# Scratch buffers of the first LayerNorm moved off the gather buffer, with the ones row of the value operand and its semaphore rearranged

A Trainium2 kernel in raw Bass, reviewed for correctness before it was run.

## The reference

~~~python
import numpy as np
import jax
import jax.numpy as jnp
def _softmax(x, axis=-1):
    return jax.nn.softmax(x, axis=axis)
def _gelu(x):
    return jax.nn.gelu(x, approximate=True)
def _silu(x):
    return jax.nn.silu(x)
def _sigmoid(x):
    return jax.nn.sigmoid(x)
def _layernorm(x, axis=-1, eps=1e-05):
    m = jnp.mean(x, axis=axis, keepdims=True)
    v = jnp.var(x, axis=axis, keepdims=True)
    return (x - m) / jnp.sqrt(v + eps)
def _scatter_add(tgt, idx, src, axis=0):
    return tgt.at[idx].add(src)
def _segment_sum(src, seg, n):
    return jax.ops.segment_sum(src, seg, n)
kernel_name = 'mk_metaformer_d1_conv_nchw128_r2_2fcd9e'
def setup_inputs(seed: int=0):
    np.random.seed(seed)
    _w = jnp.asarray
    def _rec_inputs():
        import jax
        import jax.numpy as jnp
        _gk = jax.random.key(seed)
        x = -0.0005207 + 1.001 * jax.random.normal(jax.random.fold_in(_gk, 1), (4, 64, 32, 32), jnp.float32)
        return x
    x = _rec_inputs()
    def _L0_conv_setup():
        import jax, jax.numpy as jnp
        import numpy as np
        BN_EPS = 1e-05
        def conv2d(x, w, b, s, p):
            out = jax.lax.conv_general_dilated(x, w, (s, s), [(p, p), (p, p)], dimension_numbers=('NCHW', 'OIHW', 'NCHW'))
            return out + b[None, :, None, None]
        def deform_conv2d(x, offset, mask, weight, s, p):
            B, C, H, W = x.shape
            O, _, k, _ = weight.shape
            T = k * k
            Ho, Wo = (offset.shape[2], offset.shape[3])
            off = offset.reshape(B, T, 2, Ho, Wo)
            ii = jnp.repeat(jnp.arange(k), k).astype(x.dtype)
            jj = jnp.tile(jnp.arange(k), k).astype(x.dtype)
            base_y = (jnp.arange(Ho) * s - p).astype(x.dtype)
            base_x = (jnp.arange(Wo) * s - p).astype(x.dtype)
            py = base_y[None, None, :, None] + ii[None, :, None, None] + off[:, :, 0]
            px = base_x[None, None, None, :] + jj[None, :, None, None] + off[:, :, 1]
            y0 = jnp.floor(py)
            x0 = jnp.floor(px)
            ly = py - y0
            lx = px - x0
            y0i = y0.astype(jnp.int32)
            x0i = x0.astype(jnp.int32)
            x_flat = x.reshape(B, C, H * W)
            def gather(yy, xx):
                valid = ((yy >= 0) & (yy < H) & (xx >= 0) & (xx < W)).astype(x.dtype)
                idx = jnp.clip(yy, 0, H - 1) * W + jnp.clip(xx, 0, W - 1)
                idx_f = jnp.broadcast_to(idx.reshape(B, 1, -1), (B, C, T * Ho * Wo))
                g = jnp.take_along_axis(x_flat, idx_f, axis=2).reshape(B, C, T, Ho, Wo)
                return g * valid[:, None]
            val = ((1 - ly) * (1 - lx))[:, None] * gather(y0i, x0i) + ((1 - ly) * lx)[:, None] * gather(y0i, x0i + 1) + (ly * (1 - lx))[:, None] * gather(y0i + 1, x0i) + (ly * lx)[:, None] * gather(y0i + 1, x0i + 1)
            val = val * mask[:, None]
            w_flat = weight.reshape(O, C, T)
            return jnp.einsum('bcthw,oct->bohw', val, w_flat)
        key = jax.random.key(seed)
        ks = jax.random.split(key, 8)
        B, C1, C2, H, W, k = (4, 64, 64, 32, 32, 3)
        fan_in = C1 * k * k
        return {'x': jax.random.normal(ks[0], (B, C1, H, W), jnp.float32), 'offset_w': 0.01 * jax.random.normal(ks[1], (2 * k * k, C1, k, k), jnp.float32), 'offset_b': jnp.zeros((2 * k * k,), jnp.float32), 'mask_w': 0.01 * jax.random.normal(ks[2], (k * k, C1, k, k), jnp.float32), 'mask_b': jnp.zeros((k * k,), jnp.float32), 'weight': jax.random.normal(ks[3], (C2, C1, k, k), jnp.float32) / np.sqrt(fan_in), 'bn_gamma': 0.5 + jax.random.uniform(ks[4], (C2,), jnp.float32), 'bn_beta': 0.1 * jax.random.normal(ks[5], (C2,), jnp.float32), 'bn_mean': 0.1 * jax.random.normal(ks[6], (C2,), jnp.float32), 'bn_var': 0.5 + jax.random.uniform(ks[7], (C2,), jnp.float32)}
    _L0_conv_all = _L0_conv_setup()
    _L0_conv_in = {k: v for k, v in _L0_conv_all.items() if k in ('offset_w', 'offset_b', 'mask_w', 'mask_b', 'weight', 'bn_gamma', 'bn_beta', 'bn_mean', 'bn_var')}
    del _L0_conv_all
    def _L0_ffn_setup():
        import jax, jax.numpy as jnp
        import numpy as np
        PADDED_SL = 4096
        TEMPERATURE = 1.0
        SIGMA_POW = 0.25
        def _stu_conv(phi, u, n):
            b, sl, d = u.shape
            sgn = jnp.where(jnp.arange(sl) % 2 == 0, 1.0, -1.0).astype(u.dtype)
            sgn3 = sgn[None, :, None]
            Vf = jnp.fft.rfft(phi, n=n, axis=0)
            Uf_p = jnp.fft.rfft(u, n=n, axis=1)
            Uf_m = jnp.fft.rfft(u * sgn3, n=n, axis=1)
            U_plus = jnp.fft.irfft(Vf[None, :, :, None] * Uf_p[:, :, None, :], n=n, axis=1)[:, :sl]
            U_minus = jnp.fft.irfft(Vf[None, :, :, None] * Uf_m[:, :, None, :], n=n, axis=1)[:, :sl]
            U_minus = U_minus * sgn[None, :, None, None]
            return (U_plus, U_minus)
        def _compute_spectral(u, sigma, phi, Mpp, Mpm):
            U_plus, U_minus = _stu_conv(phi, u, PADDED_SL)
            s = sigma ** SIGMA_POW
            out = jnp.einsum('btkd,k,kde->bte', U_plus, s, Mpp)
            out = out + jnp.einsum('btkd,k,kde->bte', U_minus, s, Mpm)
            return out
        def _compute_ar_u(Mu, u):
            sl = u.shape[1]
            out = jnp.zeros(u.shape[:2] + (Mu.shape[-1],), dtype=u.dtype)
            for i in range(Mu.shape[0]):
                ui = jnp.pad(u, ((0, 0), (i, 0), (0, 0)))[:, :sl]
                out = out + jnp.einsum('btd,de->bte', ui, Mu[i])
            return out
        def _stu(u, sigma, phi, Mu, Mpp, Mpm):
            return _compute_spectral(u, sigma, phi, Mpp, Mpm) + _compute_ar_u(Mu, u)
        key = jax.random.key(seed)
        ks = jax.random.split(key, 8)
        b, sl, d, K, k_u = (2, 2048, 64, 16, 3)
        x = jax.random.normal(ks[0], (b, sl, d), dtype=jnp.float32)
        sigma = jax.random.uniform(ks[1], (K,), dtype=jnp.float32, minval=0.001, maxval=1.0)
        phi = jax.random.normal(ks[2], (sl, K), dtype=jnp.float32) / np.sqrt(sl)
        M_u = jax.random.normal(ks[3], (4, k_u, d, d), dtype=jnp.float32) * 0.02
        M_phi_plus = jax.random.normal(ks[4], (4, K, d, d), dtype=jnp.float32) * 0.02
        M_phi_minus = jax.random.normal(ks[5], (4, K, d, d), dtype=jnp.float32) * 0.02
        log_weights = jnp.ones((4,), dtype=jnp.float32)
        u01 = jax.random.uniform(ks[6], (4,), dtype=jnp.float32, minval=1e-06, maxval=1.0 - 1e-06)
        gumbel = -jnp.log(-jnp.log(u01))
        return {'x': x, 'sigma': sigma, 'phi': phi, 'M_u': M_u, 'M_phi_plus': M_phi_plus, 'M_phi_minus': M_phi_minus, 'log_weights': log_weights, 'gumbel': gumbel}
    _L0_ffn_all = _L0_ffn_setup()
    _L0_ffn_in = {k: v for k, v in _L0_ffn_all.items() if k in ('sigma', 'phi', 'M_u', 'M_phi_plus', 'M_phi_minus', 'log_weights', 'gumbel')}
    del _L0_ffn_all
    return {'x': x, 'L0_conv_offset_w': _L0_conv_in['offset_w'], 'L0_conv_offset_b': _L0_conv_in['offset_b'], 'L0_conv_mask_w': _L0_conv_in['mask_w'], 'L0_conv_mask_b': _L0_conv_in['mask_b'], 'L0_conv_weight': _L0_conv_in['weight'], 'L0_conv_bn_gamma': _L0_conv_in['bn_gamma'], 'L0_conv_bn_beta': _L0_conv_in['bn_beta'], 'L0_conv_bn_mean': _L0_conv_in['bn_mean'], 'L0_conv_bn_var': _L0_conv_in['bn_var'], 'L0_ffn_sigma': _L0_ffn_in['sigma'], 'L0_ffn_phi': _L0_ffn_in['phi'], 'L0_ffn_M_u': _L0_ffn_in['M_u'], 'L0_ffn_M_phi_plus': _L0_ffn_in['M_phi_plus'], 'L0_ffn_M_phi_minus': _L0_ffn_in['M_phi_minus'], 'L0_ffn_log_weights': _L0_ffn_in['log_weights'], 'L0_ffn_gumbel': _L0_ffn_in['gumbel']}
def reference(x, L0_conv_offset_w, L0_conv_offset_b, L0_conv_mask_w, L0_conv_mask_b, L0_conv_weight, L0_conv_bn_gamma, L0_conv_bn_beta, L0_conv_bn_mean, L0_conv_bn_var, L0_ffn_sigma, L0_ffn_phi, L0_ffn_M_u, L0_ffn_M_phi_plus, L0_ffn_M_phi_minus, L0_ffn_log_weights, L0_ffn_gumbel):
    import jax
    import jax.numpy as jnp
    def _L0_conv_ref(x, offset_w, offset_b, mask_w, mask_b, weight, bn_gamma, bn_beta, bn_mean, bn_var):
        import jax, jax.numpy as jnp
        import numpy as np
        BN_EPS = 1e-05
        def conv2d(x, w, b, s, p):
            out = jax.lax.conv_general_dilated(x, w, (s, s), [(p, p), (p, p)], dimension_numbers=('NCHW', 'OIHW', 'NCHW'))
            return out + b[None, :, None, None]
        def deform_conv2d(x, offset, mask, weight, s, p):
            B, C, H, W = x.shape
            O, _, k, _ = weight.shape
            T = k * k
            Ho, Wo = (offset.shape[2], offset.shape[3])
            off = offset.reshape(B, T, 2, Ho, Wo)
            ii = jnp.repeat(jnp.arange(k), k).astype(x.dtype)
            jj = jnp.tile(jnp.arange(k), k).astype(x.dtype)
            base_y = (jnp.arange(Ho) * s - p).astype(x.dtype)
            base_x = (jnp.arange(Wo) * s - p).astype(x.dtype)
            py = base_y[None, None, :, None] + ii[None, :, None, None] + off[:, :, 0]
            px = base_x[None, None, None, :] + jj[None, :, None, None] + off[:, :, 1]
            y0 = jnp.floor(py)
            x0 = jnp.floor(px)
            ly = py - y0
            lx = px - x0
            y0i = y0.astype(jnp.int32)
            x0i = x0.astype(jnp.int32)
            x_flat = x.reshape(B, C, H * W)
            def gather(yy, xx):
                valid = ((yy >= 0) & (yy < H) & (xx >= 0) & (xx < W)).astype(x.dtype)
                idx = jnp.clip(yy, 0, H - 1) * W + jnp.clip(xx, 0, W - 1)
                idx_f = jnp.broadcast_to(idx.reshape(B, 1, -1), (B, C, T * Ho * Wo))
                g = jnp.take_along_axis(x_flat, idx_f, axis=2).reshape(B, C, T, Ho, Wo)
                return g * valid[:, None]
            val = ((1 - ly) * (1 - lx))[:, None] * gather(y0i, x0i) + ((1 - ly) * lx)[:, None] * gather(y0i, x0i + 1) + (ly * (1 - lx))[:, None] * gather(y0i + 1, x0i) + (ly * lx)[:, None] * gather(y0i + 1, x0i + 1)
            val = val * mask[:, None]
            w_flat = weight.reshape(O, C, T)
            return jnp.einsum('bcthw,oct->bohw', val, w_flat)
        s, p = (1, 1)
        offset = conv2d(x, offset_w, offset_b, s, p)
        mask = jax.nn.sigmoid(conv2d(x, mask_w, mask_b, s, p))
        out = deform_conv2d(x, offset, mask, weight, s, p)
        scale = bn_gamma / jnp.sqrt(bn_var + BN_EPS)
        out = (out - bn_mean[None, :, None, None]) * scale[None, :, None, None] + bn_beta[None, :, None, None]
        return out * jax.nn.sigmoid(out)
    def _L0_ffn_ref(x, sigma, phi, M_u, M_phi_plus, M_phi_minus, log_weights, gumbel):
        import jax, jax.numpy as jnp
        import numpy as np
        PADDED_SL = 4096
        TEMPERATURE = 1.0
        SIGMA_POW = 0.25
        def _stu_conv(phi, u, n):
            b, sl, d = u.shape
            sgn = jnp.where(jnp.arange(sl) % 2 == 0, 1.0, -1.0).astype(u.dtype)
            sgn3 = sgn[None, :, None]
            Vf = jnp.fft.rfft(phi, n=n, axis=0)
            Uf_p = jnp.fft.rfft(u, n=n, axis=1)
            Uf_m = jnp.fft.rfft(u * sgn3, n=n, axis=1)
            U_plus = jnp.fft.irfft(Vf[None, :, :, None] * Uf_p[:, :, None, :], n=n, axis=1)[:, :sl]
            U_minus = jnp.fft.irfft(Vf[None, :, :, None] * Uf_m[:, :, None, :], n=n, axis=1)[:, :sl]
            U_minus = U_minus * sgn[None, :, None, None]
            return (U_plus, U_minus)
        def _compute_spectral(u, sigma, phi, Mpp, Mpm):
            U_plus, U_minus = _stu_conv(phi, u, PADDED_SL)
            s = sigma ** SIGMA_POW
            out = jnp.einsum('btkd,k,kde->bte', U_plus, s, Mpp)
            out = out + jnp.einsum('btkd,k,kde->bte', U_minus, s, Mpm)
            return out
        def _compute_ar_u(Mu, u):
            sl = u.shape[1]
            out = jnp.zeros(u.shape[:2] + (Mu.shape[-1],), dtype=u.dtype)
            for i in range(Mu.shape[0]):
                ui = jnp.pad(u, ((0, 0), (i, 0), (0, 0)))[:, :sl]
                out = out + jnp.einsum('btd,de->bte', ui, Mu[i])
            return out
        def _stu(u, sigma, phi, Mu, Mpp, Mpm):
            return _compute_spectral(u, sigma, phi, Mpp, Mpm) + _compute_ar_u(Mu, u)
        T = x.shape[1]
        outs = []
        for i, frac in enumerate((1, 2, 4, 8)):
            xi = x[:, :T // frac]
            si = _stu(xi, sigma, phi, M_u[i], M_phi_plus[i], M_phi_minus[i])
            si = jnp.pad(si, ((0, 0), (0, T - si.shape[1]), (0, 0)))
            outs.append(si)
        y_soft = jax.nn.softmax((log_weights + gumbel) / TEMPERATURE)
        y_hard = jax.nn.one_hot(jnp.argmax(y_soft), 4, dtype=y_soft.dtype)
        weights = y_hard - jax.lax.stop_gradient(y_soft) + y_soft
        stacked = jnp.stack(outs, axis=-1)
        return jnp.sum(stacked * weights, axis=-1)
    def _gn(v, G=32, eps=1e-05):
        B_, C_, H_, W_ = v.shape
        g = v.reshape(B_, G, C_ // G, H_, W_)
        m = jnp.mean(g, axis=(2, 3, 4), keepdims=True)
        s = jnp.var(g, axis=(2, 3, 4), keepdims=True)
        return ((g - m) / jnp.sqrt(s + eps)).reshape(v.shape)
    def _ln_c(v, eps=1e-06):
        m = jnp.mean(v, axis=1, keepdims=True)
        s = jnp.var(v, axis=1, keepdims=True)
        return (v - m) / jnp.sqrt(s + eps)
    def _ln_t(v, eps=1e-05):
        m = jnp.mean(v, axis=-1, keepdims=True)
        s = jnp.var(v, axis=-1, keepdims=True)
        return (v - m) / jnp.sqrt(s + eps)
    def _to_tokens(v):
        B_, C_, H_, W_ = v.shape
        return v.reshape(B_, C_, H_ * W_).transpose(0, 2, 1)
    def _from_tokens(t, like):
        B_, C_, H_, W_ = like.shape
        return t.transpose(0, 2, 1).reshape(B_, C_, H_, W_)
    x = x + _L0_conv_ref(_ln_c(x), L0_conv_offset_w, L0_conv_offset_b, L0_conv_mask_w, L0_conv_mask_b, L0_conv_weight, L0_conv_bn_gamma, L0_conv_bn_beta, L0_conv_bn_mean, L0_conv_bn_var)
    t = _to_tokens(x)
    t = t + _L0_ffn_ref(_ln_t(t), L0_ffn_sigma, L0_ffn_phi, L0_ffn_M_u, L0_ffn_M_phi_plus, L0_ffn_M_phi_minus, L0_ffn_log_weights, L0_ffn_gumbel)
    x = _from_tokens(t, x)
    return x
_drawn_inputs = setup_inputs
def setup_inputs(seed=0):
    import zlib
    import numpy as np
    out = dict(_drawn_inputs(seed))
    spreads = {'L0_conv_offset_b': (0.0, 0.1), 'L0_ffn_log_weights': (1.0, 0.2)}
    factors = {}
    for name, (base, spread) in spreads.items():
        noise = np.random.default_rng([zlib.crc32(name.encode()), seed]).standard_normal(out[name].shape)
        drawn = base * np.exp(spread * noise) if base else spread * noise
        out[name] = jnp.asarray(drawn.astype(out[name].dtype))
    for name, factor in factors.items():
        out[name] = (out[name] * factor).astype(out[name].dtype)
    return out
~~~

## The kernel before

This version failed with a data race:

~~~text
RaceCondition: Single-core race (core 0)
WRITE(G) without proper synchronization with prior op WRITE(G) that updates gathered2 to 16, but this WRITE only waited on gathered2 >= 0. The prior op is SDMA packets on SWDGE queue 0 (qPoolDynamic) engines 0,1,2,3,4,5,6,7,8,9,10,11,12,13,14,15 (#18 on engine 0).
Prior Instruction I-201 :  PL DMACopy out=[dt.float32@G_set+4608:[[9216, 128], [1, 256]]] in=[dt.float32@corner_table0_set:[[256, 2178], [1, 256]], dt.int32@idx_set+18:[[72, 128], [1, 1]], R[Pool_last_index_199]] queue=qPoolDynamic mode=Copy oob_is_err=True cce_op=AluOpType.bypass single_packet=False ant_dge_precooked=False  update:S[gathered2]+=16
Current Instruction I-1284 : DVE TensorTensor wait:S[dve_step]>=73 out=[dt.float32@G_set+4608:[[9216, 128], [1, 1024]]] in=[dt.float32@G_set+6912:[[9216, 128], [1, 1024]], dt.float32@G_set+6912:[[9216, 128], [1, 1024]]] op=AluOpType.mult  update:S[dve_step]++1
~~~

Parts that the change does not touch are left out, as marked.

~~~python
import numpy as np
import concourse.bass as bass
from concourse import mybir
from contextlib import ExitStack
F32, F16, I32 = mybir.dt.float32, mybir.dt.float16, mybir.dt.int32
ALU, ACT, AX = mybir.AluOpType, mybir.ActivationFunctionType, mybir.AxisListType
P = 128
B, C, H, W = 4, 64, 32, 32
T = H * W
BP = B // 2
NJ = T // (2 * P)
NQ = BP * NJ
NR = 2 * NQ
BLK = 4
TAPS = 9
NOFF = 3 * TAPS
NCH = 32
ROW = 4 * C
SIDE = H + 1
PH, PW = H + 2, W + 2
K = 16
HALF = T // 2
BRANCHES = 4
HLEN = HALF + 2
HPAD = P + 2
HROW = HPAD + HALF + 2
START = 2
LN1_EPS, LN2_EPS, BN_EPS = 1e-6, 1e-5, 1e-5
U_SCALE = 32.0
PHI_SCALE = 256.0
SEGS = [(0, HALF // 8), (HALF // 8, HALF // 4), (HALF // 4, HALF // 2), (HALF // 2, HALF)]
RSQRT_SEED = float(0x5F3759DF)
TAP_HALVES = (range(0, 5), range(5, 9))
NCOL = P + 1
WARM_UP = 9
HOSTED_AT = ((3, 4, 5, 10), (11, 12, 13, 15))
def metaformer_kernel(nc, x, offset_w, offset_b, mask_w, mask_b, weight, gamma, beta, mean, var,
                      sigma, phi, m_u, m_plus, m_minus, log_weights, gumbel, ident_in, grid_in, first_row_in, out):
    ctx = ExitStack()
    with ctx:
        def sb(name, shape, dt=F32):
            return ctx.enter_context(nc.sbuf_tensor(name, shape, dt))
        def sem(name):
            return ctx.enter_context(nc.semaphore(name))
        def dram(name, shape, dt=F32):
            return nc.dram_tensor(name, shape, dt, kind="Internal").ap()
        def ap(a, offset, dims):
            return bass.AP(a.tensor, offset, dims)
        padded = dram("padded", [B, PH, PW, C])
        table = [dram(f"corner_table{i}", [2 * SIDE * SIDE, ROW]) for i in range(BP)]
        hankel = dram("filter_rows", [K, 4, HROW], F16)
        ident_swap = sb("ident_swap", [P, 3, P])
# ... lines 53 to 77 left out
        G = sb("G", [P, BLK, TAPS, ROW])
        V = sb("V", [P, 2, TAPS * C])
        vT = sb("vT", [P, 2, 5, P])
        y_chan = sb("y_chan", [P, P])
        expo = sb("expo", [P, 2, C])
# ... lines 83 to 104 left out
        m_raw = filt[:, late:late + 4096].rearrange("d (r m k e) -> d r m (k e)", r=BRANCHES, m=2, k=8)
        n_pad_flat = filt[:, late + 4096:late + 4096 + BP * PH * PW]
        n_pad = n_pad_flat.rearrange("c (b y x) -> c b y x", b=BP, y=PH)
        off_ch = filt[:, late + 6408:late + 7432].rearrange("n (b s) -> n b s", b=2)
        w_raw = filt[0:C, late + 7432:late + 8008]
        x_ch = mixw_flat[:, 0:BP * T].rearrange("c (b t) -> c b t", b=BP)
        x_rev = mixw_flat[:, BP * T:2 * BP * T].rearrange("c (b t) -> c b t", b=BP)
        w_off_dup = mixw_flat[0:NOFF, 4096:5248].rearrange("o (t h c) -> o t h c", t=TAPS, h=2)
        w_off_raw = mixw_flat[0:NOFF, 5248:5824]
        f_rows = mixw_flat[0:K, 5824:5824 + 2 * HROW].bitcast(F16).rearrange("k (p h c) -> k p h c", p=2, h=2)
        phi_sb = mixw_flat[:, 7112:7240].rearrange("s (j p k) -> s j p k", j=NJ, p=2)
        n_uT = sb("n_uT", [P, 2 * BP * (1 + HALF)])
        n_tok = n_uT[:, 0:NQ * 4 * C].rearrange("s (q b p c) -> s q b p c", q=NQ, b=2, p=2)
        uT = n_uT[:].rearrange("c (p b a) -> c p b a", p=2, b=BP)
        bank = [ctx.enter_context(nc.psum_tensor(f"bank{i}", [P, 512], F32)) for i in range(8)]
        conv_ps, acc_ps = bank[0:2], bank[2:4]
        val_ps, tail_ps, off_ps = bank[4:6], bank[6], bank[7]
        tok_ps = off_ps
        y_ps, y_chan_ps = tail_ps[:, 256:256 + 2 * C], tail_ps[:, 384:384 + P]
        s_x = [sem(f"s_x{i}") for i in range(BP)]
        s_ident, s_const, s_woff, s_w, s_bn, s_phi, s_mats, s_small = (
            sem(n) for n in ("s_ident", "s_const", "s_woff", "s_w", "s_bn", "s_phi", "s_mats", "s_small"))
        ones_ready = sem("ones_ready")
        zeroed, border_stored, padded_stored = sem("zeroed"), sem("border_stored"), [sem(f"padded_stored{i}") for i in range(BP)]
        table_stored = [sem(f"table_stored{i}") for i in range(BP)]
        x_reversed = sem("x_reversed")
        x_turned, x_copied, n_ready, n_turned, n_copied = (
            sem(n) for n in ("x_turned", "x_copied", "n_ready", "n_turned", "n_copied"))
        woff_ready, woff_turned, woff_copied = sem("woff_ready"), sem("woff_turned"), sem("woff_copied")
        w_ready, w_turned, w_copied = sem("w_ready"), sem("w_turned"), sem("w_copied")
# ... lines 135 to 155 left out
        N_SMALL = 3
        N_MATS = 5 * BRANCHES
# ... lines 158 to 164 left out
        def _(sp):
            sp.dma_start(ident_swap[:], ident_in).then_inc(s_ident, 16)
            for bp in range(BP):
                sp.dma_start(x_ch[:, bp, :], ap(x, bp * 2 * C * T, [[T, P], [1, T]])).then_inc(s_x[bp], 16)
            sp.dma_start(w_off_raw[0:2 * TAPS, :], ap(offset_w, 0, [[C * TAPS, 2 * TAPS], [1, C * TAPS]])).then_inc(s_woff, 16)
# ... lines 170 to 186 left out
            sp.wait_ge(border_stored, 16 * (2 * B + 2))
            def store_table(bp):
                sp.wait_ge(n_ready, bp + 1)
                for j in range(NJ):
                    for b2 in range(2):
                        b = 2 * bp + b2
                        dst = ap(padded, ((b * PH + 1 + H - 8 * (j + 1)) * PW + 1) * C, [[edge, 8], [2 * C, 16], [1, 2 * C]])
                        sp.dma_start(dst, n_tok[:, 4 * bp + j, b2].rearrange("s p c -> s (p c)")).then_inc(padded_stored[bp], 16)
                sp.wait_ge(padded_stored[bp], 16 * 2 * NJ)
                for b2 in range(2):
                    for cy in range(2):
                        sp.dma_start(ap(table[bp], b2 * SIDE * SIDE * ROW + cy * 2 * C, [[SIDE * ROW, SIDE], [ROW, SIDE], [1, 2 * C]]),
                                     ap(padded, ((2 * bp + b2) * PH + cy) * edge, [[edge, SIDE], [C, SIDE], [1, 2 * C]])
                                     ).then_inc(table_stored[bp], 16)
            def load_filters(ks):
                for k in ks:
                    sp.dma_start(filt_h[:, k].rearrange("s p h c -> s (p h) c"),
                                 ap(hankel, k * 4 * HROW + HPAD - 2 - (P - 1), [[1, P], [HROW, 4], [1, HLEN]])
                                 ).then_inc(filt_loaded[k], 16)
            store_table(0)
            sp.wait_ge(f_rows_ready, 1)
            sp.dma_start(ap(hankel, 0, [[4 * HROW, K], [1, 4 * HROW]]), f_rows.rearrange("k p h c -> k (p h c)")
                         ).then_inc(f_rows_stored, 16)
            sp.wait_ge(f_rows_stored, 16)
            load_filters(range(8))
            store_table(1)
            sp.wait_ge(mats_summed, 4 * BRANCHES)
            sp.wait_ge(off_turned, BP)
            sp.wait_ge(w_ready, 2)
            load_filters(range(8, K))
        @block.gpsimd
        def _(pool):
            pool.memset(zeros[:], 0.0).then_inc(zeroed, 1)
            pool.memset(n_pad_flat, 0.0)
            pool.memset(w_off[:], 0.0).then_inc(zeroed, 1)
            for bp in range(BP):
                pool.wait_ge(table_stored[bp], 16 * 4)
                for q in range(4 * bp, 4 * bp + 4):
                    pool.wait_ge(idx_ready, q + 1)
                    for k in range(BLK):
                        pool.wait_ge(v_ready[k % 2], START + 2 * q + k // 2 - 1)
                        pool.sem_inc(pool_marks, 1)
                        for tap in range(TAPS):
                            pool.indirect_dma_start(
                                G[:, k, tap, :], None, table[bp],
                                bass.IndirectOffsetOnAxis(ap=idx[:, q % 2, k, tap:tap + 1], axis=0)
                            ).then_inc(gathered[k], 16)
        @block.vector
        def _(dve):
            steps = [0]
            def link(ins):
                steps[0] += 1
                ins.then_inc(dve_step, 1)
                dve.wait_ge(dve_step, steps[0])
            def rsqrt(y, v, t):
                link(dve.tensor_scalar(t.bitcast(I32), v.bitcast(I32), 1, None, ALU.logical_shift_right))
                link(dve.tensor_scalar(y.bitcast(I32), t.bitcast(I32), -1.0, RSQRT_SEED, ALU.mult, ALU.add))
                for _ in range(3):
                    link(dve.scalar_tensor_tensor(t, y, -0.5, y, ALU.mult, ALU.mult))
                    link(dve.tensor_tensor(t, t, v, ALU.mult))
                    link(dve.scalar_tensor_tensor(y, t, 1.5, y, ALU.add, ALU.mult))
            for s in (*v_ready, y_used):
                dve.sem_inc(s, START)
            dve.memset(ones[:], 1.0).then_inc(ones_ready, 1)
            dve.memset(vT[C:C + 1, :, 4, :], 1.0)
            dve.memset(f_rows, 0.0)
            for bp in range(BP):
                dve.wait_ge(s_x[bp], 16)
                dve.tensor_copy(x_rev[:, bp, :], x_ch[:, bp, ::-1]).then_inc(x_reversed, 1)
            dve.wait_ge(s_woff, 32)
            raw = w_off_raw.rearrange("o (c t) -> o t c", t=TAPS)
            dve.tensor_copy(w_off_dup[:, :, 0, :], raw)
            dve.tensor_copy(w_off_dup[:, :, 1, :], raw).then_inc(woff_ready, 1)
            def normalise_pixels(bp):
                qs = slice(4 * bp, 4 * bp + 4)
                xs = x_tok[:, qs].rearrange("s q p b c -> s (q p b) c")
                ns = n_tok[:, qs, :, ::-1].rearrange("s q b p c -> s q p b c")
                tmp = G[:, 2 * bp, 0:4, :].rearrange("s t r -> s (t r)").rearrange("s (g c) -> s g c", c=C)
                cent = G[:, 2 * bp + 1, 0:4, :].rearrange("s t r -> s (t r)").rearrange("s (g c) -> s g c", c=C)
                dve.wait_ge(x_copied, 2 * (bp + 1))
                link(dve.tensor_reduce(stat[:, 0, :], xs, AX.X, ALU.add))
                link(dve.tensor_scalar(stat[:, 1, :], stat[:, 0, :], 1.0 / C, None, ALU.mult))
                link(dve.tensor_tensor(cent, xs, stat[:, 1, :].unsqueeze(2).broadcast_to([P, 16, C]), ALU.subtract))
                link(dve.tensor_tensor(tmp, cent, cent, ALU.mult))
                link(dve.tensor_reduce(stat[:, 2, :], tmp, AX.X, ALU.add))
                link(dve.tensor_scalar(stat[:, 3, :], stat[:, 2, :], 1.0 / C, LN1_EPS, ALU.mult, ALU.add))
                rsqrt(stat[:, 4, :], stat[:, 3, :], stat[:, 5, :])
                c5 = cent.rearrange("s (q p b) c -> s q p b c", q=4, p=2)
                r5 = stat[:, 4, :].rearrange("s (q p b) -> s q p b", q=4, p=2)
                for p in range(2):
                    last = dve.tensor_tensor(n_tok[:, qs, :, 1 - p, :], c5[:, :, p], r5[:, :, p].unsqueeze(3).broadcast_to([P, 4, 2, C]), ALU.mult)
                last.then_inc(n_ready, 1)
            def offsets(bp):
                dve.wait_ge(off_turned, bp + 1)
                for b2 in range(2):
                    dst = offs[:, 4 * bp:4 * bp + 4, b2::2, :].rearrange("s (g j) p n -> s g (j p) n", g=2)
                    src = off_ps[:, 256 * b2:256 * b2 + 256].rearrange("s (m g n) -> s g m n", m=4, g=2)
                    last = dve.tensor_tensor(dst, grid[:].rearrange("s (g m) n -> s g m n", g=2), src[:, :, :, 0:NOFF], ALU.subtract)
                last.then_inc(off_copied, 1)
                dve.wait_ge(off_copied, bp + 1)
            def masks(bp):
                m = mask[:, 4 * bp:4 * bp + 4].rearrange("s q k t -> s (q k t)")
                dve.wait_ge(mask_exp, bp + 1)
                link(dve.tensor_scalar(m, m, 1.0, None, ALU.add))
                link(dve.reciprocal(m, m))
            def positions(q, masks=None):
                slot = q % 2
                o, mk = offs[:, q], mask[:, q]
                pk = pos[:].rearrange("s k t a -> s k (t a)")
                link(dve.tensor_scalar(pk, o[:, :, 0:2 * TAPS], 0.0, float(H + 1), ALU.max, ALU.min))
                link(dve.tensor_copy(pos_i[:], pos[:]))
                link(dve.tensor_tensor(corner[:], pos_i[:], pos[:], ALU.is_gt))
                link(dve.tensor_tensor(corner[:], pos_i[:], corner[:], ALU.subtract))
                link(dve.tensor_scalar(corner[:], corner[:], float(H), None, ALU.min))
                dve.tensor_tensor(frac[:], pos[:], corner[:], ALU.subtract)
                link(dve.scalar_tensor_tensor(idx_f[:], corner[:, :, :, 0], float(SIDE), corner[:, :, :, 1], ALU.mult, ALU.add))
                dve.tensor_tensor(idx[:, slot], idx_f[:], first_row[:].unsqueeze(2).broadcast_to([P, BLK, TAPS]), ALU.add
                                  ).then_inc(idx_ready, 1)
                if masks:
                    masks()
                link(dve.tensor_scalar(anti[:], frac[:], -1.0, 1.0, ALU.mult, ALU.add))
                dve.tensor_tensor(my[:, 0], mk, anti[:, :, :, 0], ALU.mult)
                link(dve.tensor_tensor(my[:, 1], mk, frac[:, :, :, 0], ALU.mult))
                for cy in range(2):
                    dve.tensor_tensor(wts[:, slot, :, :, 2 * cy], my[:, cy], anti[:, :, :, 1], ALU.mult)
                    last = dve.tensor_tensor(wts[:, slot, :, :, 2 * cy + 1], my[:, cy], frac[:, :, :, 1], ALU.mult)
                link(last)
            def branch_logits():
                dve.wait_ge(s_small, 16 * N_SMALL)
                link(dve.tensor_tensor(br[:, 2, :], br[:, 0, :], br[:, 1, :], ALU.add))
                link(dve.tensor_reduce(br[:, 3, 0:1], br[:, 2, :], AX.X, ALU.max))
                dve.tensor_scalar(br[:, 4, :], br[:, 2, :], br[:, 3, 0:1], None, ALU.subtract).then_inc(br_ready, 1)
                for r in range(BRANCHES):
                    dve.memset(br[:, 8, r:r + 1], float(BRANCHES - r))
            def branch_weights():
                dve.wait_ge(br_exp, 1)
                link(dve.reciprocal(br[:, 3, 2:3], br[:, 3, 1:2]))
                link(dve.tensor_scalar(br[:, 6, :], br[:, 5, :], br[:, 3, 2:3], None, ALU.mult))
                link(dve.tensor_reduce(br[:, 3, 3:4], br[:, 6, :], AX.X, ALU.max))
                link(dve.scalar_tensor_tensor(br[:, 7, :], br[:, 6, :], br[:, 3, 3:4], br[:, 8, :], ALU.is_ge, ALU.mult))
                link(dve.tensor_reduce(br[:, 3, 0:1], br[:, 7, :], AX.X, ALU.max))
                link(dve.tensor_scalar(br[:, 7, :], br[:, 7, :], br[:, 3, 0:1], None, ALU.is_equal))
                link(dve.tensor_tensor(br[:, 7, :], br[:, 7, :], br[:, 6, :], ALU.subtract))
# ... lines 330 to 346 left out
            def main_weights():
                dve.wait_ge(s_bn, 16 * 6)
                bn = bn_row[C:C + 1]
                tmp = expo[C:C + 1]
                link(dve.tensor_scalar(bn[:, 3, :], bn[:, 3, :], BN_EPS, None, ALU.add))
                rsqrt(tmp[:, 0, :], bn[:, 3, :], tmp[:, 1, :])
                link(dve.tensor_tensor(bn[:, 0, :], bn[:, 0, :], tmp[:, 0, :], ALU.mult))
                link(dve.tensor_tensor(bn[:, 2, :], bn[:, 2, :], bn[:, 0, :], ALU.mult))
                dve.tensor_tensor(w_main[C:C + 1, 4, :], bn[:, 1, :], bn[:, 2, :], ALU.subtract).then_inc(w_ready, 1)
# ... lines 356 to 363 left out
                dve.wait_ge(phi_turned, 1)
                for par in range(2):
                    last = dve.tensor_reduce(f_max[:, 2 + par:3 + par], val_ps[par][0:K, :], AX.X, ALU.max, apply_absolute_value=True)
                link(last)
                link(dve.tensor_tensor(f_max[:, 0:1], f_max[:, 2:3], f_max[:, 3:4], ALU.max))
                link(dve.tensor_scalar(f_max[:, 0:1], f_max[:, 0:1], 1e-30, 1.0 / PHI_SCALE, ALU.max, ALU.mult))
                link(dve.reciprocal(f_max[:, 1:2], f_max[:, 0:1]))
                for par in range(2):
                    row = f_rows[:, par, :, HPAD:HPAD + HALF]
                    link(dve.tensor_scalar(row[:, 0, :], val_ps[par][0:K, :], f_max[:, 1:2], None, ALU.mult))
                    last = dve.scalar_tensor_tensor(row[:, 1, :], val_ps[par][0:K, :], f_max[:, 1:2], row[:, 0, :], ALU.mult, ALU.subtract)
                last.then_inc(f_rows_ready, 1)
                link(dve.reciprocal(f_max[:, 2:3], f_max[:, 1:2]))
                dve.tensor_scalar(f_diag[:], ident[0:K, 0:K], f_max[:, 2:3], None, ALU.mult).then_inc(diag_ready, 1)
            def weigh(q, p, b2):
                k = 2 * p + b2
                dve.wait_ge(gathered[k], 16 * TAPS * (q + 1))
                g = G[:, k].rearrange("s t (n c) -> s (t n) c", c=C)
                w = wts[:, q % 2, k].rearrange("s t n -> s (t n)").unsqueeze(2).broadcast_to([P, 4 * TAPS, C])
                link(dve.tensor_tensor(g, g, w, ALU.mult))
                link(dve.tensor_tensor(G[:, k, :, 0:2 * C], G[:, k, :, 0:2 * C], G[:, k, :, 2 * C:4 * C], ALU.add))
                if b2 == 0:
                    dve.wait_ge(val_turned, START + 2 * q + p)
                dve.tensor_tensor(V[:, b2].rearrange("s (t c) -> s t c", c=C), G[:, k, :, 0:C], G[:, k, :, C:2 * C], ALU.add
                                  ).then_inc(v_ready[b2], 1)
            def activate(q, p):
                r = 2 * q + p
                x2 = x_tok[:, q, p]
                dve.wait_ge(y_exp, r + 1)
                link(dve.tensor_scalar(expo[:], expo[:], 1.0, None, ALU.add))
                link(dve.reciprocal(sil[:], expo[:]))
                dve.tensor_tensor(sil[:], y_ps.rearrange("s (b c) -> s b c", b=2), sil[:], ALU.mult).then_inc(y_used, 1)
                dve.wait_ge(y_used, START + r + 1)
                link(dve.tensor_tensor(x2, x2, sil[:], ALU.add))
            def normalise(q, p):
                r = 2 * q + p
                x2 = x_tok[:, q, p]
                hi, lo = u_hi[:, q, :, p], u_lo[:, q, :, p]
                u = u_tok[:].rearrange("s (b c) -> s b c", b=2)
                link(dve.tensor_reduce(st2[:, 0, :], x2, AX.X, ALU.add))
                link(dve.tensor_scalar(st2[:, 1, :], st2[:, 0, :], 1.0 / C, None, ALU.mult))
                link(dve.tensor_tensor(cen[:], x2, st2[:, 1, :].unsqueeze(2).broadcast_to([P, 2, C]), ALU.subtract))
                link(dve.tensor_tensor(sq[:], cen[:], cen[:], ALU.mult))
                link(dve.tensor_reduce(st2[:, 2, :], sq[:], AX.X, ALU.add))
                link(dve.tensor_scalar(st2[:, 3, :], st2[:, 2, :], 1.0 / C, LN2_EPS, ALU.mult, ALU.add))
                rsqrt(st2[:, 4, :], st2[:, 3, :], st2[:, 5, :])
                dve.wait_ge(u_turned, START + r)
                link(dve.tensor_tensor(u, cen[:],
                                       st2[:, 4, :].unsqueeze(2).broadcast_to([P, 2, C]), ALU.mult))
                link(dve.tensor_scalar(hi, u, U_SCALE, None, ALU.mult))
                dve.scalar_tensor_tensor(lo, u, U_SCALE, hi, ALU.mult, ALU.subtract).then_inc(u_ready, 1)
            def finish(q, p):
                activate(q, p)
                normalise(q, p)
            dve.wait_ge(s_const, 64)
            link(dve.tensor_tensor(grid[:], grid[:], off_bias[:].unsqueeze(1).broadcast_to([P, 8, NOFF]), ALU.subtract))
            normalise_pixels(0)
            branch_logits()
            filter_rows()
            spectrum_scales()
            offsets(0)
            positions(0, lambda: masks(0))
            branch_weights()
            normalise_pixels(1)
            main_weights()
            weigh(0, 0, 0)
            offsets(1)
            positions(1)
            weigh(0, 0, 1)
            dve.wait_ge(n_turned, 4)
            dve.wait_ge(padded_stored[1], 16 * 2 * NJ)
            dve.memset(uT[:, :, :, 0:1], 0.0).then_inc(uT_zeroed, 1)
            weigh(0, 1, 0)
            dve.wait_ge(f_scale_ready, 1)
            dve.scalar_tensor_tensor(f_scale[:], off_ps[:, 0:K], 1.0 / U_SCALE, sig[:, 3, :], ALU.mult, ALU.mult
                                     ).then_inc(f_scale_done, 1)
            finish(0, 0)
            weigh(0, 1, 1)
            masks(1)
            weigh(1, 0, 0)
            finish(0, 1)
            weigh(1, 0, 1)
            for q in range(1, NQ):
                if q + 1 < NQ:
                    positions(q + 1)
                weigh(q, 1, 0)
                finish(q, 0)
                weigh(q, 1, 1)
                if q + 1 < NQ:
                    weigh(q + 1, 0, 0)
                finish(q, 1)
                if q + 1 < NQ:
                    weigh(q + 1, 0, 1)
        @block.scalar
        def _(act):
            for i, v in enumerate((sigma, log_weights, gumbel)):
                dst = sig[:, 0, :] if i == 0 else br[:, i - 1, :]
                act.dma_start(dst, ap(v, 0, [[0, P], [1, K if i == 0 else BRANCHES]])).then_inc(s_small, 16)
            act.dma_start(w_raw, ap(weight, 0, [[C * TAPS, C], [1, C * TAPS]])).then_inc(s_w, 16)
            for i, v in enumerate((gamma, var)):
                act.dma_start(bn_col[:, i:i + 1], ap(v, 0, [[1, C], [1, 1]])).then_inc(s_bn, 16)
            for i, v in enumerate((gamma, beta, mean, var)):
                act.dma_start(bn_row[C:C + 1, i, :], ap(v, 0, [[C, 1], [1, C]])).then_inc(s_bn, 16)
            for s in (u_copied, *conv_copied):
                act.sem_inc(s, START)
            act.wait_ge(ones_ready, 1)
            act.activation(f_max[:, 0:1], ones[:, 0:1], ACT.Exp)
            for g in range(4):
                bp, jj = divmod(g, 2)
                act.wait_ge(x_turned, g + 1)
                act.copy(x_tok[:, 4 * bp + 2 * jj:4 * bp + 2 * jj + 2].rearrange("s q p b c -> s (q p b c)"),
                         bank[g][:]).then_inc(x_copied, 1)
            act.wait_ge(woff_turned, 1)
            act.wait_ge(zeroed, 2)
            act.copy(w_off[:, :, 0:NOFF], bank[6][:, 0:TAPS * NOFF].rearrange("c (t n) -> c t n", t=TAPS)).then_inc(woff_copied, 1)
            load_matrices(act, 1, m_minus)
            for r in range(BRANCHES):
                act.dma_start(mu_raw[:, r, :].rearrange("d (i e) -> d i e", i=3),
                              ap(m_u, r * 3 * C * C, [[C, C], [C * C, 3], [1, C]])).then_inc(s_mats, 16)
            def lay_out_normalised(bp):
                for jj in range(2):
                    act.wait_ge(n_turned, 2 * bp + jj + 1)
                    for p in range(2):
                        last = act.copy(n_pad[:, bp, 17 - 16 * jj:33 - 16 * jj, 2 - p:2 - p + W - 1:2],
                                        bank[2 + jj][:, 256 * p:256 * p + 256].rearrange("c (y x) -> c y x", x=16))
                    last.then_inc(n_copied, 1)
            def lay_out_offsets(bp):
                act.wait_ge(off_done, bp + 1)
                if bp:
# ... lines 493 to 517 left out
            def copy_values(r):
                act.wait_ge(val_turned, START + r + 1)
                for b2 in range(2):
                    act.copy(vT[:, b2, 0:4, :], val_ps[b2][:].rearrange("k (m s) -> k m s", m=4))
                act.copy(vT[0:C, :, 4, :], tail_ps[0:C, 0:256].rearrange("k (b s) -> k b s", b=2)).then_inc(val_copied, 1)
            def copy_convolved(r):
                act.wait_ge(y_convolved, r + 1)
# ... lines 525 to 585 left out
        def _(pe):
# ... lines 587 to 611 left out
            def turn_normalised(bp):
                pe.wait_ge(n_ready, bp + 1)
                pe.wait_ge(x_copied, 4)
                if bp:
# ... lines 616 to 652 left out
                            src = 256 * (1 - p) + P * (1 - j2)
                            last = pe.matmul(off_ps[:, col:col + 64], off_ch[:, b2, src:src + P], fold, start=True, stop=True)
                last.then_inc(off_turned, 1)
            pe.wait_ge(woff_copied, 1)
            keep_warm(WARM_UP)
            turn_normalised(0)
            keep_warm(1)
            convolve_offsets(0)
            turn_offsets(0)
            pe.wait_ge(w_diag_ready, 1)
            pe.wait_ge(s_mats, 16 * N_MATS)
            for r in range(BRANCHES):
                for p in range(2):
                    for kh in range(2):
                        rows = slice(C * kh, C * kh + C)
                        b = 2 * p + kh
                        if r:
                            pe.wait_ge(mats_ready, 4 * (r - 1) + b + 1)
                        pe.matmul(bank[b][:], w_diag[rows, r, 0, :], m_raw[rows, r, 0],
                                  start=(r == 0), stop=False, skip_group_check=True)
                        pe.matmul(bank[b][:], w_diag[rows, r, 1 + p, :], m_raw[rows, r, 1],
                                  start=False, stop=(r == BRANCHES - 1), skip_group_check=True).then_inc(mats_summed, 1)
                if r:
                    pe.wait_ge(mu_ready, r)
                pe.matmul(bank[6][:, 0:3 * C], w_diag[0:C, r, 0, :], mu_raw[:, r, :], start=(r == 0),
                          stop=(r == BRANCHES - 1), skip_group_check=True).then_inc(mu_summed, 1)
            turn_normalised(1)
            convolve_offsets(1)
            turn_offsets(1)
            pe.wait_ge(w_ready, 2)
            pe.wait_ge(mu_ready, BRANCHES)
            for m in range(5):
                rows = min(P, (TAPS - 2 * m) * C)
                last = pe.transpose(bank[6][0:rows, C * m:C * m + C], w_scaled[:, P * m:P * m + rows], ident[0:C, 0:C])
            last.then_inc(w_turned, 1)
            pe.wait_ge(diag_ready, 1)
            pe.wait_ge(off_copied, BP)
            pe.matmul(off_ps[:, 0:K], ones[:], f_diag[:], start=True, stop=True).then_inc(f_scale_ready, 1)
            def turn_values(r):
                for b2 in range(2):
                    pe.wait_ge(v_ready[b2], START + r + 1)
                pe.wait_ge(y_used, START + r)
                for b2 in range(2):
                    for m in range(4):
                        pe.transpose(val_ps[b2][:, P * m:P * m + P], V[:, b2, P * m:P * m + P], ident)
                    last = pe.transpose(tail_ps[0:C, P * b2:P * b2 + P], V[:, b2, 4 * P:4 * P + C], ident)
                last.then_inc(val_turned, 1)
            def convolve_values(r):
                pe.wait_ge(val_copied, r + 1)
                pe.sem_inc(pe_marks, 1)
                for m in range(5):
                    rows = min(P, (TAPS - 2 * m) * C + 1)
                    for b2 in range(2):
                        last = pe.matmul(y_chan_ps[C * b2:C * b2 + C, :], w_main[0:rows, m, :], vT[0:rows, b2, m, :],
                                         start=(m == 0), stop=(m == 4))
                last.then_inc(y_convolved, 1)
            def turn_convolved(r):
                pe.wait_ge(y_copied, r + 1)
                pe.transpose(y_ps, y_chan[:], ident).then_inc(y_done, 1)
            def turn_tokens(r):
                pe.wait_ge(u_ready, r + 1)
                pe.wait_ge(u_copied, START + r)
                pe.matmul(tok_ps[:, 0:P], u_tok[:], swap, start=True, stop=True).then_inc(u_turned, 1)
            pe.wait_ge(w_copied, 1)
            pe.wait_ge(f_scale_done, 1)
            for r in range(2):
                turn_values(r)
                convolve_values(r)
                turn_convolved(r)
                turn_tokens(r)
            for n in range(NQ):
                bp, j = divmod(n, NJ)
                seg0, nseg = unit_ranges(j)
                acc = acc_ps[n % 2]
                ranges = [(s, max(SEGS[s][0], P * j) - P * j, min(SEGS[s][1], P * j + P) - P * j)
                          for s in range(seg0, seg0 + nseg)]
                def convolve(k):
                    if n == 0:
                        pe.wait_ge(filt_loaded[k], 16)
                    for b2 in range(2):
                        pe.wait_ge(conv_copied[b2], START + K * n + k)
                        if j == 0:
                            for e, (u, part) in enumerate(((u_hi, 0), (u_hi, 1), (u_lo, 0))):
                                for src in range(2):
                                    h = filt_h[:, k, src, part, 2 - src:2 - src + P]
                                    h = bass.AP(h.tensor, h.offset, [h.ap[0], [(1, -1)[src] * 2 * HLEN + src, 2], [1, P]])
                                    last = pe.matmul(conv_ps[b2][C * src:C * src + C, 0:2 * P].rearrange("c (p a) -> c p a", p=2),
                                                     u[:, NJ * bp, b2, src], h, start=(e == 0), stop=(e == 2))
                            last.then_inc(conv_done[b2], 1)
                            continue
                        for j2 in range(j + 1):
                            c0 = 1 + P * (j - j2)
                            for e, (u, part) in enumerate(((u_hi, 0), (u_hi, 1), (u_lo, 0))):
                                h = filt_h[:, k, :, part, c0:c0 + NCOL]
                                last = pe.matmul(conv_ps[b2][:, 0:2 * NCOL].rearrange("c (t a) -> c t a", t=2),
                                                 u[:, NJ * bp + j2, b2].rearrange("s p c -> s (p c)"), h,
                                                 start=(j2 == 0 and e == 0), stop=(j2 == j and e == 2))
                        last.then_inc(conv_done[b2], 1)
                def mix(k):
                    for b2 in range(2):
                        pe.wait_ge(conv_copied[b2], START + K * n + k + 1)
                    pe.sem_inc(pe_marks, 1)
                    for s, a0, a1 in ranges:
                        for p in range(2):
                            for b2 in range(2):
                                last = pe.matmul(acc[C * b2:C * b2 + C, P * p + a0:P * p + a1], mixw[:, s, p, C * k:C * k + C],
                                                 u_conv[:, k % 2, b2, p, a0:a1], start=False, stop=False,
                                                 skip_group_check=True)
                    return last
                if n >= 2:
                    pe.wait_ge(out_copied, n - 1)
                pe.wait_ge(u_copied, START + 2 * n + 2)
                for p in range(2):
                    pe.matmul(acc[:, P * p:P * p + P], x_tok[:, n, p].rearrange("s b c -> s (b c)"), swap,
                              start=p == 0, stop=False, skip_group_check=True)
                for lag in range(3):
                    (src, shift), (src1, shift1) = [((p - lag) % 2, (p - lag) // 2) for p in range(2)]
                    for s, a0, a1 in ranges:
                        for b2 in range(2):
                            half = slice(C * b2, C * b2 + C)
                            u = uT[half, src, bp, 1 + P * j + shift + a0:1 + P * j + shift + a1]
                            u = bass.AP(u.tensor, u.offset, [u.ap[0], [(src1 - src) * BP * (1 + HALF) + shift1 - shift, 2], u.ap[-1]])
                            pe.matmul(acc[half, 0:2 * P].rearrange("e (p a) -> e p a", p=2)[:, :, a0:a1], mu[half, s, lag, :], u,
                                      start=False, stop=False, skip_group_check=True)
                for k in range(K):
                    convolve(k)
                    if k:
                        mix(k - 1)
                    if n == NQ - 1:
# ... lines 782 to 796 left out
_INS = ['x', 'L0_conv_offset_w', 'L0_conv_offset_b', 'L0_conv_mask_w', 'L0_conv_mask_b', 'L0_conv_weight',
        'L0_conv_bn_gamma', 'L0_conv_bn_beta', 'L0_conv_bn_mean', 'L0_conv_bn_var', 'L0_ffn_sigma', 'L0_ffn_phi',
        'L0_ffn_M_u', 'L0_ffn_M_phi_plus', 'L0_ffn_M_phi_minus', 'L0_ffn_log_weights', 'L0_ffn_gumbel']
def constants():
# ... lines 801 to 808 left out
    return {"ident": np.stack([np.eye(P), np.eye(P)[::-1], np.tile(np.eye(C), (2, 2))], 1).astype(np.float32), "grid": grid, "first_row": np.tile(first, (P, 1))}
def kernel(**inputs):
# ... lines 811 to 816 left out
    for name, a in [(n, inputs[n]) for n in _INS] + list(constants().items()):
        a = _np.ascontiguousarray(a)
        arrays[f"in_{name}_dram"] = a
        args.append(nc.dram_tensor(f"in_{name}_dram", a.shape, _mybir.dt.from_np(a.dtype), kind="ExternalInput").ap())
    args.append(nc.dram_tensor("out_0_dram", (B, C, H, W), _mybir.dt.float32, kind="ExternalOutput").ap())
# ... lines 822 to 825 left out
~~~

## The change

The first LayerNorm used slices of `G` as scratch. In its second half this collided with corner gathers that were already landing in `G`. The new version puts the squares in `V` and the centred pixels in `vT`, neither of which is used until the first `weigh`. Because `cent` now covers part of the ones row in `vT`, that row is set after `normalise_pixels(1)`, and a second count of `ones_ready` announces it to the tensor engine.

~~~diff
--- before.py
+++ after.py
@@ -247,9 +247,8 @@
                     link(dve.scalar_tensor_tensor(y, t, 1.5, y, ALU.add, ALU.mult))
             for s in (*v_ready, y_used):
                 dve.sem_inc(s, START)
             dve.memset(ones[:], 1.0).then_inc(ones_ready, 1)
-            dve.memset(vT[C:C + 1, :, 4, :], 1.0)
             dve.memset(f_rows, 0.0)
             for bp in range(BP):
                 dve.wait_ge(s_x[bp], 16)
                 dve.tensor_copy(x_rev[:, bp, :], x_ch[:, bp, ::-1]).then_inc(x_reversed, 1)
@@ -260,10 +259,10 @@
             def normalise_pixels(bp):
                 qs = slice(4 * bp, 4 * bp + 4)
                 xs = x_tok[:, qs].rearrange("s q p b c -> s (q p b) c")
                 ns = n_tok[:, qs, :, ::-1].rearrange("s q b p c -> s q p b c")
-                tmp = G[:, 2 * bp, 0:4, :].rearrange("s t r -> s (t r)").rearrange("s (g c) -> s g c", c=C)
-                cent = G[:, 2 * bp + 1, 0:4, :].rearrange("s t r -> s (t r)").rearrange("s (g c) -> s g c", c=C)
+                tmp = V[:].rearrange("s b n -> s (b n)")[:, 0:16 * C].rearrange("s (g c) -> s g c", c=C)
+                cent = vT[:].rearrange("s b m n -> s (b m n)")[:, 0:16 * C].rearrange("s (g c) -> s g c", c=C)
                 dve.wait_ge(x_copied, 2 * (bp + 1))
                 link(dve.tensor_reduce(stat[:, 0, :], xs, AX.X, ALU.add))
                 link(dve.tensor_scalar(stat[:, 1, :], stat[:, 0, :], 1.0 / C, None, ALU.mult))
                 link(dve.tensor_tensor(cent, xs, stat[:, 1, :].unsqueeze(2).broadcast_to([P, 16, C]), ALU.subtract))
@@ -424,8 +423,10 @@
             offsets(0)
             positions(0, lambda: masks(0))
             branch_weights()
             normalise_pixels(1)
+            dve.wait_ge(n_ready, BP)
+            dve.memset(vT[C:C + 1, :, 4, :], 1.0).then_inc(ones_ready, 1)
             main_weights()
             weigh(0, 0, 0)
             offsets(1)
             positions(1)
@@ -713,8 +714,9 @@
                 pe.wait_ge(u_ready, r + 1)
                 pe.wait_ge(u_copied, START + r)
                 pe.matmul(tok_ps[:, 0:P], u_tok[:], swap, start=True, stop=True).then_inc(u_turned, 1)
             pe.wait_ge(w_copied, 1)
+            pe.wait_ge(ones_ready, 2)
             pe.wait_ge(f_scale_done, 1)
             for r in range(2):
                 turn_values(r)
                 convolve_values(r)
~~~

## The check

The check is the build for the chip, then a run in the instruction-level simulator with its race detector on. The run must end, and the outputs must be finite and agree with the reference within bounds. The ways it can end:

A. it passes
B. a data race: two accesses to the same memory (SBUF, PSUM or DRAM) that nothing orders, a PSUM bank conflict among them
C. a semaphore race: a wait that different increments can meet, or an increment or clear that is not ordered with a wait and can change what the wait sees
D. deadlock or hang: instructions wait on each other for ever, whether the build finds the cycle, the simulator stops, or the run times out
E. NaN or inf turns up in an output or on the way
F. wrong values: finite, but they differ from the reference by more than the check allows
G. a read of memory that was never written or still holds another tile's data, or an access out of bounds
H. the build refuses the kernel: no space, an operand or instruction that the hardware rules do not allow, or a check of the builder such as low-precision accumulation
I. the chip stops the program with an error

## The review, before the run

**Reported race.** `tmp` and `cent` no longer touch `G`, so its writers are only the gathers and `weigh`. Reuse of `G[:, k]` is gated by `v_ready[k % 2] >= START + 2*q + k//2 - 1`. For q=1, k=0 that is 3, reached by `weigh(0,0,0)`. Safe.

**Sizes.** `V` has 2·576 = 1152 elements per partition and `vT` has 2·5·128 = 1280. Both hold 16·64 = 1024. Every element is written before it is read.

**`V` reuse.** The write and the reduce of `tmp` are both linked, so the first `weigh` write comes after them. Safe.

**`vT` reuse.**
- `cent` covers columns 0..1023, which includes the b=0 ones row at 512..639.
- The last readers of `cent` are the two `n_tok` multiplies, and the second one increments `n_ready`.
- `dve.wait_ge(n_ready, BP)` therefore orders the memset after them.
- ACT's `copy_values` comes later through `v_ready`, the PE transposes and `val_turned`. Its block-4 write covers partitions 0..63 only, so it is disjoint from partition 64.

**`ones_ready`.** Both increments come from the vector engine in program order. ACT waits for 1 and PE waits for 2. Neither wait is ambiguous.

**`idx` and `wts` slots.** `positions(2)` reuses slot 0 after `weigh(0,1,1)`, so all q=0 gathers have landed. Safe.

**`n_tok` under `uT`.** The memset waits for `n_turned` 4 and `padded_stored[1]` 128. SP issues those stores only after waiting for `padded_stored[0]`. Safe.

The old run stopped at `dve_step` 73, so everything after that point is unproven. The remaining start-up handshake has to be followed with numbers.

Vector engine order after `positions(1)`:
1. `weigh(0, 0, 1)`.
2. The `uT` memset.
3. `weigh(0, 1, 0)`.
4. `dve.wait_ge(f_scale_ready, 1)`, then the `f_scale` op with `.then_inc(f_scale_done, 1)`.

Inside `weigh(0, 1, 0)`, b2 is 0, so it executes `dve.wait_ge(val_turned, START + 2 * q + p)`, which is 2 + 0 + 1 = 3. The `START` offset accounts for 2 of these. `copy_values(0)` also uses `START + r + 1` = 3 to mean that the first transposes are done. The third count can only come from `turn_values(0)`. That requirement is real, because `V[:, 0]` has a single slot and is still the operand of round 0.

PE order:
1. The matmul that increments `f_scale_ready`.
2. `pe.wait_ge(w_copied, 1)`.
3. `pe.wait_ge(ones_ready, 2)`.
4. `pe.wait_ge(f_scale_done, 1)`.
5. `turn_values(0)`, whose last transpose increments `val_turned`.

So PE needs `f_scale_done` before `turn_values(0)`. The vector engine produces `f_scale_done` only after `weigh(0, 1, 0)`, and `weigh(0, 1, 0)` needs `turn_values(0)`. This is a two-engine cycle. No other increment of either semaphore is visible, and each engine runs its stream in order.

The wait protects `off_ps`, which `turn_tokens` reuses as `tok_ps`, so nothing before `turn_tokens(0)` needs it. Placed before the loop, it also blocks the transposes. The change leaves both lines alone, and the earlier race stopped the run before they were reached.

Either of two edits would break the cycle. The `f_scale` op can go before `weigh(0, 1, 0)`, where `f_scale_ready` needs only `offsets(1)`. Alternatively, the PE wait can move into the first `turn_tokens`.

Remaining doubts are the omitted lines: the exact initial count of `val_turned`, the bank reuse in `turn_normalised(1)`, and any alias of `V` or `vT`. A race there could be raised before the stall.

Least trusted place: `pe.wait_ge(f_scale_done, 1)` against `weigh(0, 1, 0)`.

A 0.09, B 0.10, C 0.02, D 0.73, E 0.01, F 0.02, G 0.01, H 0.01, I 0.01

Forecast: D

## The result

The version deadlocked.

~~~text
DeadlockException: Deadlock detected!
simulate(): machine quiescent with 21 timeline(s) still parked — deadlock:
  core 0 I-1423: parked on SemWait { wait: SyncWait { sync_type: semaphore, id: 160, ant_name: Some("val_turned"), wait_mode: sem_ge_imm, wait_value: Some(3), wait_reg: None }, receive_overhead_ns: 7 }
  core 0 I-1425: parked on DeviceAcquire { device: Engine { engine: DVE, component: WAIT_STAGE }, role: OTHER, parts: DeviceParts { mask: 65535, mode: 0 } }
  core 0 I-1427: parked on DeviceAcquire { device: Engine { engine: DVE, component: WAIT_STAGE }, role: OTHER, parts: DeviceParts { mask: 65535, mode: 0 } }
  core 0 I-1429: parked on DeviceAcquire { device: Engine { engine: DVE, component: WAIT_STAGE }, role: OTHER, parts: DeviceParts { mask: 65535, mode: 0 } }
  core 0 I-1431: parked on DeviceAcquire { device: Engine { engine: DVE, component: WAIT_STAGE }, role: OTHER, parts: DeviceParts { mask: 65535, mode: 0 } }
  core 0 I-1433: parked on DeviceAcquire { device: Engine { engine: DVE, component: WAIT_STAGE }, role: OTHER, parts: DeviceParts { mask: 65535, mode: 0 } }
  core 0 I-1435: parked on DeviceAcquire { device: Engine { engine: DVE, component: WAIT_STAGE }, role: OTHER, parts: DeviceParts { mask: 65535, mode: 0 } }
  core 0 I-1437: parked on DeviceAcquire { device: Engine { engine: DVE, component: WAIT_STAGE }, role: OTHER, parts: DeviceParts { mask: 65535, mode: 0 } }
  core 0 I-1439: parked on DeviceAcquire { device: Engine { engine: DVE, component: WAIT_STAGE }, role: OTHER, parts: DeviceParts { mask: 65535, mode: 0 } }
  core 0 I-1447: parked on DeviceAcquire { device: Engine { engine: DVE, component: ISSUE_QUEUE }, role: OTHER, parts: DeviceParts { mask: 65535, mode: 0 } }
  core 0 I-2655: parked on SemWait { wait: SyncWait { sync_type: semaphore, id: 160, ant_name: Some("val_turned"), wait_mode: sem_ge_imm, wait_value: Some(3), wait_reg: None }, receive_overhead_ns: 8 }
  core 0 I-2656: parked on DeviceAcquire { device: Engine { engine: Activation, component: WAIT_STAGE }, role: OTHER, parts: DeviceParts { mask: 65535, mode: 0 } }
  core 0 I-2657: parked on DeviceAcquire { device: Engine { engine: Activation, component: WAIT_STAGE }, role: OTHER, parts: DeviceParts { mask: 65535, mode: 0 } }
  core 0 I-2659: parked on DeviceAcquire { device: Engine { engine: Activation, component: WAIT_STAGE }, role: OTHER, parts: DeviceParts { mask: 65535, mode: 0 } }
  core 0 I-2661: parked on DeviceAcquire { device: Engine { engine: Activation, component: WAIT_STAGE }, r
~~~

## The repair

A later version passed the same check. Against the failing version:

~~~diff
--- before.py
+++ after.py
@@ -428,22 +428,22 @@
             dve.memset(vT[C:C + 1, :, 4, :], 1.0).then_inc(ones_ready, 1)
             main_weights()
             weigh(0, 0, 0)
             offsets(1)
             positions(1)
             weigh(0, 0, 1)
             dve.wait_ge(n_turned, 4)
             dve.wait_ge(padded_stored[1], 16 * 2 * NJ)
             dve.memset(uT[:, :, :, 0:1], 0.0).then_inc(uT_zeroed, 1)
-            weigh(0, 1, 0)
             dve.wait_ge(f_scale_ready, 1)
             dve.scalar_tensor_tensor(f_scale[:], off_ps[:, 0:K], 1.0 / U_SCALE, sig[:, 3, :], ALU.mult, ALU.mult
                                      ).then_inc(f_scale_done, 1)
+            weigh(0, 1, 0)
             finish(0, 0)
             weigh(0, 1, 1)
             masks(1)
             weigh(1, 0, 0)
             finish(0, 1)
             weigh(1, 0, 1)
             for q in range(1, NQ):
                 if q + 1 < NQ:
                     positions(q + 1)
~~~

## Which parts matter

Each of these was run through the same check:

- only the part of the repair at lines 437 to 437 (from `weigh(0, 1, 0)`) of the failing version: deadlocked, as before
- only the part of the repair at lines 441 to 441 (from `finish(0, 0)`) of the failing version: deadlocked, as before

## Why

The fault is a cycle between the vector engine and PE. It is made of lines that the change does not touch.

Vector engine order after `positions(1)`:
1. `weigh(0, 0, 1)`, then the `uT` memset.
2. `weigh(0, 1, 0)`. With b2 = 0 it runs `dve.wait_ge(val_turned, START + 2 * q + p)`, which is 2 + 0 + 1 = 3.
3. `dve.wait_ge(f_scale_ready, 1)`.
4. The `f_scale` op with `.then_inc(f_scale_done, 1)`.

PE order:
1. The matmul with `.then_inc(f_scale_ready, 1)`.
2. `pe.wait_ge(w_copied, 1)` and `pe.wait_ge(ones_ready, 2)`.
3. `pe.wait_ge(f_scale_done, 1)`.
4. `turn_values(0)`, which ends in `last.then_inc(val_turned, 1)`.

With both orders fixed, step 2 of the vector engine needs step 4 of PE. Step 4 of PE lies behind step 3, which needs step 4 of the vector engine, and that lies behind step 2. Neither engine can move.

The message agrees. I-1423 is parked on `val_turned` with `wait_value: Some(3)`, and DVE instructions queue up behind it. Among the vector engine's waits on `val_turned`, `weigh(0, 0, 0)` asks for 2, `weigh(0, 1, 0)` for 3 and `weigh(1, 0, 0)` for 4, so 3 names `weigh(0, 1, 0)`.

I-2655 also waits for 3 and is followed by queued Activation instructions. That fits `copy_values(0)`, whose `START + r + 1` is 3. It is a victim, because it too needs the transposes of `turn_values(0)`.

The printed message breaks off before any PE entry, so PE standing at `f_scale_done` is inferred from the code and the repair.

The kernel before held the same cycle. Its race was reported at the write to `G_set+4608`. That offset is 2·2304, so it is `G[:, 2]`, the old `tmp` of `normalise_pixels(1)`, which comes earlier in the vector engine's code than `weigh(0, 1, 0)`. Moving the scratch let the run go far enough to stall.

The repair moves `weigh(0, 1, 0)` behind the `f_scale` op. Then `f_scale_done` depends on `f_scale_ready`. PE raises that after waits such as `w_ready`, `diag_ready` and `off_copied`, and the vector engine's shares of these are issued earlier. PE goes on to `turn_values(0)`, `val_turned` reaches 3, and `weigh(0, 1, 0)` finishes.

This is a cure. Every wait stays in place: `V[:, 0]` is still held until the first transposes have read it, and `off_ps` until `f_scale` has been read out, before `turn_tokens` writes it as `tok_ps`.

Both halves of the move are needed, as the part runs show:
- With only the new call after the `f_scale` op, the old call still stands in front, and so does the cycle.
- With only the old call deleted, the run also deadlocked. Its message is not printed. By the code, `v_ready[0]` stays at START + 1 = 3. `turn_values(1)` waits for 4, while `weigh(1, 0, 0)` waits for `val_turned` 4, which only `turn_values(1)` can bring. That is a different cycle, caused by the missing call.

The new scratch in `V` and `vT`, the moved ones row and `pe.wait_ge(ones_ready, 2)` have nothing to do with the stall. They stand unchanged in the version that passed.

## On a chip

The fault would also hang a chip, though no chip run is shown: both waits are real semaphore waits in streams that cannot skip them, so the kernel would never finish and would end in a timeout. This rests on the code and on the Trainium skill's page "Debugging Trainium Hangs", which lists an unsatisfiable set of semaphore waits among the usual causes of a kernel hang.

## The review in hindsight

The review was right in letter and in cause. Two steps decided it. It noted that the old run "stopped at `dve_step` 73, so everything after that point is unproven", and it then followed the start-up handshake beyond the changed lines. Working `START + 2 * q + p` out to 3 and listing both engines' orders side by side exposed the cycle. The first of its two proposed edits is the repair that passed. The second, moving the PE wait into the first `turn_tokens`, is not run.

One small flaw is the remark that `f_scale_ready` "needs only `offsets(1)`". PE also passes `pe.wait_ge(w_ready, 2)`, `pe.wait_ge(mu_ready, BRANCHES)` and `pe.wait_ge(diag_ready, 1)` before that matmul. What the printed lines show the vector engine owing to these, in `main_weights()` and `filter_rows()`, is issued earlier (who raises `mu_ready` is not printed), and the repaired version passed, so the advice holds, but the reason given was too short.

## What to carry to other kernels

When a change removes the error that stopped a run, code after that point has not been shown to work, so trace it as if it were new. For each wait, put a number on it, find the engine that makes the last increment, and list what that engine must pass first; a cycle shows when two such lists name each other. When a call is moved to break a cycle, keep its increments: here, deleting the call without adding it back deadlocked as well.
